# A change to a kernel

A Trainium2 kernel in raw Bass. Each change is traced through the code before it is run; then its result is given, and at the end why.

## The inputs

The reference program's inputs, by name, type and shape:

~~~text
L0_attn_x: float32 [8, 1024, 256]
L0_attn_Wg: float32 [4, 256, 256]
L0_attn_bg: float32 [4, 256]
L0_attn_Wv: float32 [4, 256, 256]
L0_attn_bv: float32 [4, 256]
L0_attn_Wd: float32 [4, 256, 256]
L0_attn_bd: float32 [4, 256]
L0_attn_gate_W: float32 [256, 4]
L0_ffn_ln_g: float32 [256]
L0_ffn_ln_b: float32 [256]
L0_ffn_bn_g: float32 [256]
L0_ffn_bn_b: float32 [256]
L0_ffn_bn_mean: float32 [256]
L0_ffn_bn_var: float32 [256]
L0_ffn_Wr: float32 [256, 8]
L0_ffn_br: float32 [8]
L0_ffn_W_down: float32 [8, 256, 64]
L0_ffn_b_down: float32 [8, 64]
L0_ffn_W_up: float32 [8, 64, 256]
L0_ffn_b_up: float32 [8, 256]
~~~

## The kernel

This version passes the check below. Parts that the changes do not touch are left out, as marked.

~~~python
from collections import namedtuple
from contextlib import ExitStack
import concourse.bass as bass
from concourse import mybir
ALU = mybir.AluOpType
ACT = mybir.ActivationFunctionType
AX = mybir.AxisListType
F32 = mybir.dt.float32
F16 = mybir.dt.float16
I32 = mybir.dt.int32
P = 128
EPS = 1e-5
X_SCALE = 2.0 ** 11
W_SCALE = 2.0 ** 8
H_SCALE = 2.0 ** 6
Q_W = 1 / (X_SCALE * W_SCALE)
GATE, DECAY, VALUE = range(3)
KINDS = (GATE, DECAY, VALUE)
BANKS = 3
# ... lines 20 to 22 left out
def mixer_kernel(nc, x, Wg, bg, Wv, bv, Wd, bd, gate_W, ln_g, ln_b, bn_g, bn_b, bn_mean, bn_var,
                 Wr, br, W_down, b_down, W_up, b_up, out):
    B, S, D = x.shape
    M = Wg.shape[0]
    E, _, H = W_down.shape
    KT = D // P
    T = S // P
    C = S // CHUNK
    PLANES = M * KT
    EVAC = PLANES * 3 * C
# ... lines 33 to 35 left out
    LN_G, LN_B, BN_G, BN_B, BN_MEAN, BN_VAR = (3 * PLANES + KT * j for j in range(6))
# ... lines 37 to 40 left out
    HB = UP2 + D
    EXPERT = HB + 2
    x_t = x.rearrange("b (t p) d -> b p t d", p=P)
    out_t = out.rearrange("b (t p) d -> b p t d", p=P)
    comb_dram = nc.dram_tensor("comb_dram", [2, M * S], F32, kind="Internal").ap()
    with ExitStack() as ctx:
        def sb(name, shape, dt=F32):
            return ctx.enter_context(nc.sbuf_tensor(name, shape, dt))
        def sem(name):
            return ctx.enter_context(nc.semaphore(name))
# ... lines 51 to 64 left out
        rank_init = sb("rank_init", [P, T, M])
        order8 = sb("order8", [P, E])
        route_mul = sb("route_mul", [P, KT])
# ... lines 68 to 74 stand in the diff
        u_split = sb("u_split", [P, 2, KT, S], F16)
        uh, ul = u_split[:, 0], u_split[:, 1]
        gate_s = sb("gate_s", [P, 2, S])
        value_s = sb("value_s", [P, 2, S])
        decay_s = sb("decay_s", [P, 2, S])
        hid = sb("hid", [P, PLANES, S])
        comb_all = sb("comb_all", [P, M, S])
        carry = sb("carry", [P, PLANES])
        h32 = sb("h32", [P, S])
        up_in1 = sb("up_in1", [P, S], F16)
# ... lines 85 to 101 stand in the diff
        chosen = sb("chosen", [P, T, M])
        chosen_logit = sb("chosen_logit", [P, T, M])
        pair_sum = sb("pair_sum", [P, T])
        margin = sb("margin", [P, T, M])
# ... lines 106 to 112 left out
        r1 = sb("r1", [P, 8])
        index = sb("index", [P, 1], I32)
        ps_main = ctx.enter_context(nc.psum_tensor("ps_main", [P, BANKS, CHUNK], F32))
        ps_aux = ctx.enter_context(nc.psum_tensor("ps_aux", [P, 4, CHUNK], F32))
# ... lines 117 to 122 left out
        ps_tok = ps_aux[:].rearrange("p b (a d) -> p (b a) d", a=2)
# ... lines 124 to 134 left out
        main_read = sem("main_read")
        decay_ready = sem("decay_ready")
        input_ready = sem("input_ready")
        scanned = sem("scanned")
        carried = sem("carried")
        weighed = sem("weighed")
        x_loaded = [sem(f"x_loaded{c}") for c in range(C)]
        x_link = sem("x_link")
        x_root_in, x_root, x_scaled = sem("x_root_in"), sem("x_root"), sem("x_scaled")
        x_normed = sem("x_normed")
        x_turned = sem("x_turned")
        xh_ready, xl_ready = sem("xh_ready"), sem("xl_ready")
        gates_done, mix_link, margin_ready = sem("gates_done"), sem("mix_link"), sem("margin_ready")
        share_ready, comb_ready, comb_turned = sem("share_ready"), sem("comb_ready"), sem("comb_turned")
# ... lines 149 to 158 stand in the diff
        index_seen, expert_loaded = sem("index_seen"), sem("expert_loaded")
        down_done, hp_ready = sem("down_done"), sem("hp_ready")
        h_ready, hh_ready = sem("h_ready"), sem("hh_ready")
# ... lines 162 to 170 stand in the diff
            run(turn(0, 0), turn(0, 1), None)
            with eng.Fori(0, B // 2 - 1) as j:
# ... lines 173 to 179 left out
        def chunks(c):
            return range(C) if c is None else (c,)
        def tokens(c):
            return slice(0, S) if c is None else chunk(c)
        def tiles(c):
            return range(T) if c is None else range(c * T // C, (c + 1) * T // C)
        def span(c):
            return slice(tiles(c)[0], tiles(c)[-1] + 1)
        def units(c):
            return C if c is None else 1
        def done(b, c=None):
            return C * b.n + (C if c is None else c + 1)
        def pieces(b):
            if b.cut:
                return [Piece(PLANES * c + p, p, c) for c in range(C) for p in range(PLANES)]
            return [Piece(p, p, None) for p in range(PLANES)]
        def banks(b):
# ... lines 197 to 209 stand in the diff
            def load_x_chunk(b, c):
# ... lines 211 to 219 stand in the diff
                             ).then_inc(w_loaded[m][kind], 16)
# ... lines 221 to 223 left out
            def load_comb(nx, m):
                sp.dma_start(comb_all[:, m, :],
                             comb_dram[nx.par, m * S:(m + 1) * S].rearrange("(a s) -> a s", a=1)
                             .broadcast_to([P, S])).then_inc(comb_loaded[m], 16)
            def save_comb(nx):
                sp.wait_ge(comb_copied, nx.n + 1)
                sp.dma_start(comb_dram[nx.par].rearrange("(r p) -> r p", p=P), comb_rows[:]
                             ).then_inc(comb_saved, 16)
                sp.wait_ge(comb_saved, 16 * nx.n + 16)
            def load_expert(pv):
                sp.wait_ge(index_ready, 2 * pv.n + 2)
                sp.sem_inc(index_seen, 1)
                e = sp.value_load(index[0:1, 0:1], min_val=0, max_val=E - 1)
# ... lines 237 to 249 stand in the diff
            load_matrix(0, DECAY)
# ... lines 251 to 260 left out
            for a in range(2):
                sp.dma_start(vec_rows[row:row + E, a * H:(a + 1) * H], b_down).then_inc(vecs_loaded, 16)
# ... lines 263 to 277 left out
            for m in (2, 3):
                sp.wait_ge(w_hi_ready, 3 * (m - 1))
                sp.wait_ge(w_lo_ready, 3 * (m - 1))
                load_mixer(m)
# ... lines 282 to 305 stand in the diff
                for part in range(2 * C):
# ... lines 307 to 313 stand in the diff
            pool.memset(ident[:], 0.0).then_inc(ident_zero, 1)
# ... lines 315 to 319 left out
            for m in range(M):
                pool.memset(rank_init[:, :, m], float(M - 1 - m)).then_inc(pool_consts, 1)
            for e in range(E):
                pool.memset(order8[:, e:e + 1], float(E - e)).then_inc(pool_consts, 1)
            def power(key, ready, rooted, b, c=None):
                pool.wait_ge(ready, done(b, c))
                pool.tensor_tensor(root[key][:, span(c)], root_in[key][:, span(c)], neg_half[:, span(c)],
                                   ALU.pow).then_inc(rooted, units(c))
            pool.wait_ge(pool_consts, 2 + M + E)
            for c in range(C):
                power("x", x_root_in, x_root, Batch(0, 0, False), c)
# ... lines 331 to 368 stand in the diff
                    power("y", y_root_in, y_root, bt, c)
            iterations(pool, run, last)
        @block.scalar
        def _(act):
            first = Batch(0, 0, False)
# ... lines 374 to 378 left out
            def high_x(nx, c=None):
                for cc in chunks(c):
                    for k in range(KT):
                        act.wait_ge(x_turned, KT * C * nx.n + KT * cc + k + 1)
                        act.activation(xh[:, nx.par, k, chunk(cc)], ps_aux[:, KT * cc + k], ACT.Copy
                                       ).then_inc(xh_ready, 1)
# ... lines 385 to 407 left out
            def high_u(pv, c=None):
                for cc in chunks(c):
                    for k in range(KT):
                        act.wait_ge(u_turned, KT * C * pv.n + KT * cc + k + 1)
                        act.activation(uh[:, k, chunk(cc)], ps_aux[:, KT * cc + k], ACT.Copy,
                                       accum_out=u_sums[:, k, cc:cc + 1]).then_inc(uh_ready, 1)
            def router_sigmoids(pv):
                act.wait_ge(delta_ready, pv.n + 1)
                act.activation(r8[:, 1], r8[:, 0], ACT.Sigmoid)
                act.activation(r8[:, 2], r8[:, 0], ACT.Sigmoid, scale=-1.0).then_inc(sig_ready, 1)
            def hidden_part(pv, c):
                act.wait_ge(down_done, done(pv, c))
                act.activation(h32[H:P, chunk(c)], ps_aux[H:P, 2 + c], ACT.Identity,
                               bias=expert[H:P, HB:HB + 2].bitcast(F32), scale=Q_W * H_SCALE).then_inc(hp_ready, 1)
            def high_h(pv, c):
                act.wait_ge(h_ready, done(pv, c))
                act.activation(up_in1[0:H, chunk(c)], h32[0:H, chunk(c)], ACT.Relu).then_inc(hh_ready, 1)
            act.wait_ge(pool_consts, 2 + M + E)
            act.activation(share[:, 0, 0:1], ones[:, 0:1], ACT.Sigmoid)
            mixer_high(0)
            high_x(first, 0)
            act.wait_ge(gw_loaded, 16)
# ... lines 430 to 464 stand in the diff
                        router_sigmoids(pv)
                    if i in (33, 34):
                        hidden_part(pv, i - 33)
# ... lines 468 to 479 stand in the diff
                for c in range(C):
                    hidden_part(bt, c)
# ... lines 482 to 488 stand in the diff
            def linker(sem_, base, unit=1):
                count = [0]
                def link(ins):
                    count[0] += unit
                    ins.then_inc(sem_, unit)
                    dve.wait_ge(sem_, base + count[0])
# ... lines 495 to 511 stand in the diff
                                         w_hi[:, 3 * m + kind], ALU.mult, ALU.subtract).then_inc(w_lo_ready, 1)
            def mixer_low(m):
                for kind in KINDS:
                    low_matrix(m, kind)
# ... lines 516 to 546 stand in the diff
                        dve.wait_ge(xh_ready, KT * C * nx.n + KT * cc + k + 1)
                        dve.tensor_tensor(xl[:, nx.par, k, chunk(cc)], ps_aux[:, KT * cc + k],
                                          xh[:, nx.par, k, chunk(cc)], ALU.subtract).then_inc(xl_ready, 1)
            def rank_mixers(nx):
# ... lines 551 to 556 left out
                for d in range(1, M):
                    n = M - d
                    ins = dve.tensor_tensor(b[:, :, at:at + n], logit[:, :, 0:n], logit[:, :, d:M], ALU.is_ge)
# ... lines 560 to 583 left out
            def scan(bt, pc, first):
# ... lines 585 to 594 left out
                dve.tensor_tensor_scan(states(pc), staged(decay_s, pc, pc.c), staged(value_s, pc, pc.c), start,
                                       ALU.mult, ALU.add).then_inc(scanned, 1)
            def weigh(bt, pc):
                m, half = divmod(pc.plane, KT)
                dve.wait_ge(scanned, PLANES * bt.n + pc.q + 1)
# ... lines 600 to 602 left out
                if pc.c == 0:
                    dve.tensor_copy(carry[:, pc.plane:pc.plane + 1], src[:, CHUNK - 1:CHUNK]).then_inc(carried, 1)
# ... lines 605 to 634 stand in the diff
                        dve.wait_ge(uh_ready, KT * C * pv.n + KT * cc + k + 1)
                        dve.tensor_tensor(ul[:, k, chunk(cc)], ps_aux[:, KT * cc + k], uh[:, k, chunk(cc)],
                                          ALU.subtract).then_inc(ul_ready, 1)
# ... lines 638 to 646 left out
            def route_logits(pv):
# ... lines 648 to 651 left out
                dve.tensor_scalar(r8[:, 0], r8[:, 3], r1[:, 0:1], None, ALU.subtract).then_inc(delta_ready, 1)
            def route_pick(pv):
                link = linker(route_link, ROUTE_LINKS * pv.n + 6)
                dve.wait_ge(sig_ready, pv.n + 1)
                link(dve.reciprocal(r8[:, 4], r8[:, 2]))
                link(dve.tensor_tensor(r8[:, 5], r8[:, 4], r8[:, 1], ALU.mult))
                link(dve.tensor_reduce(r1[:, 1:2], r8[:, 5], AX.X, ALU.add))
                link(dve.reciprocal(r1[:, 2:3], r1[:, 1:2]))
                link(dve.tensor_scalar(r8[:, 6], r8[:, 5], r1[:, 2:3], None, ALU.mult))
                link(dve.tensor_reduce(r1[:, 3:4], r8[:, 6], AX.X, ALU.max))
                link(dve.scalar_tensor_tensor(r8[:, 7], r8[:, 6], r1[:, 3:4], order8[:], ALU.is_equal, ALU.mult))
# ... lines 663 to 669 stand in the diff
                                         ALU.mult, ALU.add).then_inc(h_ready, 1)
            def low_h(pv, c=None):
                for cc in chunks(c):
                    dve.wait_ge(hh_ready, done(pv, cc))
                dve.tensor_copy(up_in2[0:H, tokens(c)], up_in1[0:H, tokens(c)])
                dve.scalar_tensor_tensor(up_in1[H:P, tokens(c)], h32[0:H, tokens(c)], 0.0, up_in1[0:H, tokens(c)],
# ... lines 676 to 710 stand in the diff
                    ins.then_inc(out_ready, C)
            first = Batch(0, 0, False)
            dve.memset(up_in2[H:P, :], 0.0)
# ... lines 714 to 723 stand in the diff
            low_matrix(0, VALUE)
            low_x(first, 1)
            dve.wait_ge(gw_hi_ready, 1)
            dve.scalar_tensor_tensor(gw[:, :, 1], gw_stage[:], W_SCALE, gw[:, :, 0], ALU.mult, ALU.subtract
                                     ).then_inc(gw_lo_ready, 1)
            dve.wait_ge(pool_consts, 2 + M + E)
            def prepare_router(link):
# ... lines 731 to 733 left out
                dve.tensor_scalar(small[:, 0], v["var"], EPS, None, ALU.add).then_inc(bn_root_in, 1)
# ... lines 735 to 750 left out
            def prepare_up(link):
                up1 = experts[:, :, UP1:UP2]
                up2 = experts[:, :, UP2:HB]
                link(dve.tensor_scalar(up1, up_stage, W_SCALE, None, ALU.mult))
                dve.scalar_tensor_tensor(up2[0:H], up_stage[0:H], W_SCALE, up1[0:H], ALU.mult, ALU.subtract
                                         ).then_inc(experts_ready, 1)
            def prepare_up_biases(link):
                up2 = experts[:, :, UP2:HB]
                for row in (64, 96):
                    r = slice(row, row + 1)
                    ins = dve.tensor_scalar(up2[r], up_bias_stage[r], W_SCALE, None, ALU.mult)
                    if row == 64:
                        ins.then_inc(experts_ready, 1)
                link(ins)
                dve.scalar_tensor_tensor(up2[r], up_bias_stage[r], W_SCALE, up2[r], ALU.mult, ALU.subtract
                                         ).then_inc(experts_ready, 1)
            def prepare_hidden_biases(link):
                dve.wait_ge(bias_turned, 1)
# ... lines 769 to 780 stand in the diff
                    mixer_low(1)
                    rank_mixers(bt)
# ... lines 783 to 785 left out
                    for row in (64, 96):
                        dve.memset(up_in2[row:row + 1, :], H_SCALE).then_inc(consts, 1)
# ... lines 788 to 793 left out
# ... lines 794 to 843 stand in the diff
                piece(bt, pcs[0])
                residual(pv)
# ... lines 846 to 852 stand in the diff
                piece(bt, pcs[6])
# ... lines 854 to 864 left out
                piece(bt, pcs[11])
                scale_y(pv)
                for q in (12, 13):
# ... lines 868 to 874 stand in the diff
                t_moments(bt, 0)
# ... lines 876 to 882 stand in the diff
                route_logits(bt)
                route_pick(bt)
# ... lines 885 to 896 left out
        def _(pe):
            def turn_rows(ready, c):
                for cc in chunks(c):
                    for k in range(KT):
                        for t in tiles(cc):
                            ins = pe.transpose(ps_aux[:, KT * cc + k, tile(t % (T // C))],
# ... lines 903 to 922 left out
            def product(bt, i, bank, first):
# ... lines 924 to 934 left out
                for k in range(KT):
                    for w, v in ((w_hi, xh), (w_lo, xh), (w_hi, xl)):
                        ins = pe.matmul(ps_main[:, i % BANKS], w[:, 3 * m + kind, k, half * P:(half + 1) * P],
                                        v[:, bt.par, k, chunk(c)], start=(n == 0), stop=(n == 3 * KT - 1))
                        n += 1
                ins.then_inc(main_filled, 1)
            def turn_plane(pv, p, c=None):
                m, k = divmod(p, KT)
                pe.wait_ge(weighed, PLANES * pv.n + PLANES * (c or 0) + p + 1)
                for t in tiles(c):
                    ins = pe.matmul(ps_tok[:, t, k * P:(k + 1) * P], hid[:, p, tile(t)], ident[:],
                                    is_transpose=True, start=(p == 0 and t % 2 == 0), stop=(m == M - 1),
# ... lines 947 to 956 stand in the diff
                    pe.wait_ge(u_first_ready, 1)
                else:
                    pe.wait_ge(u_ready, C * pv.n + units(c))
# ... lines 960 to 963 left out
            def down(pv):
                pe.wait_ge(expert_loaded, 16 * pv.n + 16)
                pe.wait_ge(ul_ready, KT * C * (pv.n + 1))
                for c in range(C):
                    i = 0
                    for k in range(KT):
                        for v in (uh, ul):
                            ins = pe.matmul(ps_aux[:, 2 + c], expert[:, 2 * k * H:(2 * k + 2) * H],
# ... lines 972 to 974 left out
            def up(pv, c=None):
                pe.wait_ge(up_in_ready, done(pv, c))
                for t in tiles(c):
                    pe.matmul(ps_tok[:, t], up_in1[:, tile(t)], expert[:, UP1:UP2], start=True, stop=False)
                    ins = pe.matmul(ps_tok[:, t], up_in2[:, tile(t)], expert[:, UP2:HB], start=False, stop=True)
# ... lines 980 to 983 left out
            def hidden_bias():
# ... lines 985 to 988 left out
                for e in range(E):
                    for k in range(KT):
                        ins = pe.matmul(ps_bias[:, e:e + 1], down_stage[:, e, k], vecs[:, LN_B + k:LN_B + k + 1],
                                        start=(k == 0), stop=(k == KT - 1))
                ins.then_inc(bias_turned, 1)
            def run(bt, nx, pv):
                for i, bank in enumerate(banks(bt)):
                    if not pv:
# ... lines 997 to 1006 left out
# ... lines 1007 to 1036 stand in the diff
                        route(pv)
                    if i == 34:
                        down(pv)
# ... lines 1040 to 1049 stand in the diff
                route(bt)
# ... lines 1051 to 1073 left out
~~~

## The check

Each version is built for the chip and then run in the instruction-level simulator with its race detector on. The run must end, and the outputs must be finite and agree with the reference within bounds. A version can fail by a data race, a semaphore race, a deadlock, NaN or inf, wrong values, a read of memory that it has not written, or a refusal by the build. The simulator fills memory that was never written with NaN and refuses most reads of bytes that still belong to an earlier tile.

## Change 1, to the kernel above

~~~diff
--- before.py
+++ after.py
@@ -68,7 +68,7 @@
         route_add = sb("route_add", [P, KT])
         small = sb("small", [P, 8, KT])
         x_in = sb("x_in", [P, 2, T, D])
-        resid = sb("resid", [P, T, D])
+        resid = sb("resid", [P, 2, T, D])
         normed = sb("normed", [P, T, D])
         xh = sb("xh", [P, 2, KT, S], F16)
         xl = sb("xl", [P, 2, KT, S], F16)
@@ -85,17 +85,13 @@
         up_in2 = sb("up_in2", [P, S], F16)
         down_stage = u_split[:].bitcast(F32).rearrange("p a k (e j) -> p (a k e) j", j=P).rearrange(
             "p (e k) j -> p e k j", k=KT)
-        up_stage = resid[:]
+        up_stage = resid[:, 1]
         up_bias_stage = hid[:, 6:8].rearrange("p a (e j) -> p (a e) j", j=D)
         stats = {k: sb("stats_" + k, [P, T, 6]) for k in "xaty"}
-        moments = {k: sb("moments_" + k, [P, 5, T]) for k in "xaty"}
+        moments = {k: sb("moments_" + k, [P, 4, T]) for k in "xaty"}
         root_in = {k: sb("root_in_" + k, [P, T]) for k in "xaty"}
         root = {k: sb("root_" + k, [P, T]) for k in "xaty"}
-        mul_by = {k: sb("mul_by_" + k, [P, T]) for k in "xty"}
-        mean = {k: sb("mean_" + k, [P, T]) for k in "xt"}
-        shift_t = sb("shift_t", [P, T])
-        add_y = sb("add_y", [P, T])
-        shift_a = sb("shift_a", [P, T])
+        shift = {k: sb("shift_" + k, [P, T]) for k in "xaty"}
         logit = sb("logit", [P, T, M])
         beats = sb("beats", [P, 6, T])
         rank = sb("rank", [P, T, M])
@@ -149,10 +145,10 @@
         comb_copied, comb_saved = sem("comb_copied"), sem("comb_saved")
         comb_loaded = [sem(f"comb_loaded{m}") for m in range(M)]
         a_turned, a_link, a_root_in, a_root = sem("a_turned"), sem("a_link"), sem("a_root_in"), sem("a_root")
-        t_free, t_ready, t_link = sem("t_free"), sem("t_ready"), sem("t_link")
+        resid_loaded, t_ready, t_link = sem("resid_loaded"), sem("t_ready"), sem("t_link")
         t_root_in, t_root, t_scaled, u_ready, u_turned = (
             sem("t_root_in"), sem("t_root"), sem("t_scaled"), sem("u_ready"), sem("u_turned"))
-        t_factor, u_first_ready = sem("t_factor"), sem("u_first_ready")
+        u_first_ready = sem("u_first_ready")
         uh_ready, ul_ready = sem("uh_ready"), sem("ul_ready")
         route_link, z_ready, route_done = sem("route_link"), sem("z_ready"), sem("route_done")
         delta_ready, sig_ready, index_ready = sem("delta_ready"), sem("sig_ready"), sem("index_ready")
@@ -162,9 +158,9 @@
         up_in_ready, up_done = sem("up_in_ready"), sem("up_done")
         y_link, y_root_in, y_root, out_link = sem("y_link"), sem("y_root_in"), sem("y_root"), sem("out_link")
         y_scaled = sem("y_scaled")
-        y_used, y_normed = sem("y_used"), sem("y_normed")
+        y_normed = sem("y_normed")
         out_ready, out_stored = sem("out_ready"), sem("out_stored")
-        MIX_LINKS, ROUTE_LINKS, STAT_LINKS, OUT_LINKS = 12, 13, 4, 2
+        MIX_LINKS, ROUTE_LINKS, STAT_LINKS, OUT_LINKS = 12, 14, 3, 1
         def iterations(eng, run, last):
             def turn(j, r):
                 return Batch(2 * j + r, r % 2, False)
@@ -197,13 +193,13 @@
             return [(pc, c, kind) for pc in pieces(b) for c in chunks(pc.c) for kind in KINDS]
         def banks_before(pc):
             return 3 * pc.q * (C if pc.c is None else 1)
-        y_rows = x_in[:, 0]
+        late_rows = x_in[:, 0]
         def staged(buf, pc, c):
             return buf[:, pc.q % 2, tokens(c) if pc.c is None else chunk(pc.q // 2 % 2)]
         def states(pc):
             return hid[:, pc.plane, tokens(pc.c)]
         def t_rows(b):
-            return x_in[:, b.par] if b.cut else resid
+            return resid[:, b.par]
         block = ctx.enter_context(nc.Block())
         @block.sync
         def _(sp):
@@ -211,9 +207,6 @@
                 sp.dma_start(x_in[:, b.par, span(c)],
                              x_t[bass.ds(b.n, 1), :, span(c)].rearrange("a p t d -> p (a t) d")
                              ).then_inc(x_loaded[c], 16)
-            def load_x(b):
-                for c in range(C):
-                    load_x_chunk(b, c)
             def load_matrix(m, kind):
                 w = {GATE: Wg, DECAY: Wd, VALUE: Wv}[kind]
                 sp.dma_start(w_stage[:, m % 2, kind], w[m].rearrange("(k p) e -> p k e", p=P)
@@ -237,13 +230,17 @@
                 sp.dma_start(expert[:].bitcast(I32),
                              experts[:].bitcast(I32)[:, bass.ds(e, 1), :].rearrange("p a c -> p (a c)")
                              ).then_inc(expert_loaded, 16)
+            def load_resid(bt):
+                sp.wait_ge(out_stored, 16 * bt.n)
+                sp.dma_start(resid[:, bt.par], x_t[bass.ds(bt.n, 1)].rearrange("a p t d -> p (a t) d")
+                             ).then_inc(resid_loaded, 16)
             def store(pv):
                 sp.wait_ge(out_ready, done(pv))
-                sp.dma_start(out_t[bass.ds(pv.n, 1)].rearrange("a p t d -> p (a t) d"), resid[:]
+                sp.dma_start(out_t[bass.ds(pv.n, 1)].rearrange("a p t d -> p (a t) d"), resid[:, pv.par]
                              ).then_inc(out_stored, 16)
             first = Batch(0, 0, False)
-            sp.sem_inc(t_free, 1)
-            sp.sem_inc(y_used, 1)
+            sp.sem_inc(y_normed, 1)
+            sp.sem_inc(out_stored, 16)
             load_x_chunk(first, 0)
             load_matrix(0, GATE)
             load_x_chunk(first, 1)
@@ -282,24 +279,20 @@
             save_comb(first)
             for m in range(M):
                 load_comb(first, m)
+            sp.dma_start(resid[:, 0], x_t[0]).then_inc(resid_loaded, 16)
             def run(bt, nx, pv):
                 if pv:
-                    sp.wait_ge(t_ready, done(pv))
-                load_x(nx)
-                if pv:
                     sp.wait_ge(experts_ready, 6)
+                    load_resid(bt)
                     load_expert(pv)
                 save_comb(nx)
-                for m in range(M - 1):
+                for m in range(M):
                     sp.wait_ge(weighed, PLANES * bt.n + KT * (m + 1))
                     load_comb(nx, m)
                 if pv:
                     store(pv)
-                    sp.wait_ge(out_stored, 16 * pv.n + 16)
-                    sp.sem_inc(t_free, 1)
-                sp.wait_ge(weighed, PLANES * bt.n + PLANES)
-                load_comb(nx, M - 1)
             def last(bt, pv):
+                load_resid(bt)
                 load_expert(pv)
                 load_expert(bt)
                 store(pv)
@@ -307,7 +300,7 @@
                     sp.wait_ge(out_ready, C * bt.n + part + 1)
                     s = slice(part * T // (2 * C), (part + 1) * T // (2 * C))
                     sp.dma_start(out_t[bt.n, :, s], t_rows(bt)[:, s]).then_inc(out_stored, 16)
-                sp.wait_ge(out_stored, 16 * (B - 1 + 2 * C))
+                sp.wait_ge(out_stored, 16 * (B + 2 * C))
             iterations(sp, run, last)
         @block.gpsimd
         def _(pool):
@@ -331,38 +324,22 @@
             def bn_power():
                 pool.wait_ge(bn_root_in, 1)
                 pool.tensor_tensor(small[:, 1], small[:, 0], neg_half[:, 0:KT], ALU.pow).then_inc(bn_root, 1)
-            def multiply(bt, pc):
-                pool.wait_ge(main_read, EVAC * bt.n + banks_before(pc) + 3 * len(chunks(pc.c)))
-                v = staged(value_s, pc, pc.c)
-                pool.tensor_tensor(v, staged(gate_s, pc, pc.c), v, ALU.mult).then_inc(input_ready, 1)
             def run(bt, nx, pv):
-                pcs = pieces(bt)
-                for p in range(PLANES):
-                    if p == 1:
-                        if pv:
-                            power("a", a_root_in, a_root, pv)
-                        else:
-                            bn_power()
-                    if p == 2 and pv:
-                        power("t", t_root_in, t_root, pv)
-                    if p == 3:
-                        power("x", x_root_in, x_root, nx)
-                    multiply(bt, pcs[p])
-                    if p == 6 and pv:
-                        power("y", y_root_in, y_root, pv)
+                if not pv:
+                    bn_power()
+                power("x", x_root_in, x_root, nx)
+                if pv:
+                    power("a", a_root_in, a_root, pv)
+                if pv:
+                    power("t", t_root_in, t_root, pv)
+                if pv:
+                    power("y", y_root_in, y_root, pv)
             def last(bt, pv):
-                pcs = pieces(bt)
-                for pc in pcs[:-1]:
-                    if pc.q == 2:
-                        power("a", a_root_in, a_root, pv)
-                    multiply(bt, pc)
-                    if pc.q == 3:
-                        power("t", t_root_in, t_root, pv)
-                    if pc.q == 14:
-                        power("a", a_root_in, a_root, bt, 0)
-                    if pc.q == 11:
-                        power("y", y_root_in, y_root, pv)
-                power("a", a_root_in, a_root, bt, 1)
+                power("a", a_root_in, a_root, pv)
+                power("t", t_root_in, t_root, pv)
+                power("y", y_root_in, y_root, pv)
+                for c in range(C):
+                    power("a", a_root_in, a_root, bt, c)
                 for c in range(C):
                     power("t", t_root_in, t_root, bt, c)
                 for c in range(C):
@@ -430,35 +407,64 @@
             act.activation(gw[:, :, 0], gw_stage[:], ACT.Copy, scale=W_SCALE).then_inc(gw_hi_ready, 1)
             high_x(first, 1)
             act.wait_ge(vecs_ready, 1)
+            def load_x(nx):
+                for c in range(C):
+                    act.dma_start(x_in[:, nx.par, span(c)],
+                                  x_t[bass.ds(nx.n, 1), :, span(c)].rearrange("a p t d -> p (a t) d")
+                                  ).then_inc(x_loaded[c], 16)
+            def normalise(key, rows, ts, ready, count):
+                for t in ts:
+                    ins = act.activation(normed[:, t], rows[:, t], ACT.Identity, bias=shift[key][:, t:t + 1],
+                                         scale=root[key][:, t:t + 1])
+                if ts[-1] in (T - 1, T // C - 1) and count:
+                    ins.then_inc(ready, count)
+            def normalise_t(pv, ts):
+                act.wait_ge(t_scaled, done(pv))
+                normalise("t", t_rows(pv), ts, u_ready, C if ts[-1] == T - 1 else 0)
+            def normalise_x(nx, ts):
+                act.wait_ge(x_scaled, done(nx))
+                normalise("x", x_in[:, nx.par], ts, x_normed, C if ts[-1] == T - 1 else 0)
+            def scale_rows(b, ts, rows):
+                for t in ts:
+                    act.activation(rows[:, t], ps_tok[:, t], ACT.Identity, bias=shift["y"][:, t:t + 1],
+                                   scale=root["y"][:, t:t + 1]).then_inc(y_normed, 1)
             def run(bt, nx, pv):
                 for i, bank in enumerate(banks(bt)):
+                    if i == 1:
+                        load_x(nx)
                     if pv:
-                        if i in (24, 25):
-                            high_u(pv, i - 24)
-                        if i == 29:
+                        if i in (17, 18):
+                            normalise_t(pv, tiles(i - 17))
+                        if i in (21, 22):
+                            high_u(pv, i - 21)
+                        if i == 26:
                             router_sigmoids(pv)
-                        if i in (37, 38):
-                            hidden_part(pv, i - 37)
-                        if i in (39, 40):
-                            high_h(pv, i - 39)
+                        if i in (30, 31):
+                            hidden_part(pv, i - 30)
+                        if i in (32, 33):
+                            high_h(pv, i - 32)
+                        if i == 45:
+                            act.wait_ge(y_scaled, pv.n + 1)
+                        if i >= 45:
+                            scale_rows(pv, {45: (0, 1), 46: (2, 3, 4), 47: (5, 6, 7)}[i], normed)
                     elif i == 8:
                         shares(bt)
                     elif i in (3, 9, 15):
                         mixer_high(1 + (i - 3) // 6)
-                    if i in (33, 34):
-                        high_x(nx, i - 33)
-                    if i == 40:
+                    if i in (23, 24):
+                        normalise_x(nx, tiles(i - 23))
+                    if i in (27, 28):
+                        high_x(nx, i - 27)
+                    if i == 38:
                         shares(nx)
                     evacuate(bt, i, bank, pv is None)
-            def scale_rows(ts):
-                for t in ts:
-                    act.activation(y_rows[:, t], ps_tok[:, t], ACT.Identity, bias=add_y[:, t:t + 1],
-                                   scale=mul_by["y"][:, t:t + 1]).then_inc(y_normed, 1)
             def last(bt, pv):
                 for i, bank in enumerate(banks(bt)):
+                    if i in (18, 19):
+                        normalise_t(pv, tiles(i - 18))
                     if i >= EVAC - T + 1:
                         act.wait_ge(y_scaled, pv.n + 1)
-                        scale_rows([i - (EVAC - T + 1)])
+                        scale_rows(pv, [i - (EVAC - T + 1)], late_rows)
                     if i in (23, 24):
                         high_u(pv, i - 23)
                     if i == 27:
@@ -468,12 +474,9 @@
                     if i in (34, 35):
                         high_h(pv, i - 34)
                     evacuate(bt, i, bank, False)
-                scale_rows([T - 1])
+                scale_rows(pv, [T - 1], late_rows)
                 act.wait_ge(t_scaled, done(bt, 0))
-                for t in tiles(0):
-                    ins = act.activation(normed[:, t], t_rows(bt)[:, t], ACT.Identity, bias=shift_t[:, t:t + 1],
-                                         scale=mul_by["t"][:, t:t + 1])
-                ins.then_inc(u_first_ready, 1)
+                normalise("t", t_rows(bt), tiles(0), u_first_ready, 1)
                 for c in range(C):
                     high_u(bt, c)
                 router_sigmoids(bt)
@@ -482,7 +485,7 @@
                     high_h(bt, c)
                 for c in range(C):
                     act.wait_ge(y_scaled, B + c)
-                    scale_rows(tiles(c))
+                    scale_rows(bt, tiles(c), late_rows)
             iterations(act, run, last)
         @block.vector
         def _(dve):
@@ -495,17 +498,25 @@
                 return link
             def chunk_linker(sem_, links, b, c):
                 return linker(sem_, C * links * b.n + links * (c or 0), units(c))
-            def moments_of(key, rows, link, c=None):
+            def moments_of(key, rows, link, rooted, b, c=None, eps=EPS * D, factor=1.0):
                 for t in tiles(c):
                     ins = dve.bn_stats(out=stats[key][:, t], in_=rows(t))
                 link(ins)
                 even, odd = stats[key][:, span(c), 0:3], stats[key][:, span(c), 3:6]
                 mom = moments[key][:, :, span(c)]
                 dve.tensor_tensor(mom[:, 0], even[:, :, 1], odd[:, :, 1], ALU.add)
-                dve.tensor_tensor(mom[:, 1], even[:, :, 2], odd[:, :, 2], ALU.add)
-                link(dve.tensor_tensor(mom[:, 2], even[:, :, 1], odd[:, :, 1], ALU.subtract))
-                link(dve.tensor_tensor(mom[:, 3], mom[:, 2], mom[:, 2], ALU.mult))
-                link(dve.scalar_tensor_tensor(mom[:, 4], mom[:, 3], D / 4, mom[:, 1], ALU.mult, ALU.add))
+                dve.scalar_tensor_tensor(mom[:, 2], even[:, :, 2], eps, odd[:, :, 2], ALU.add, ALU.add)
+                link(dve.tensor_tensor(mom[:, 1], even[:, :, 1], odd[:, :, 1], ALU.subtract))
+                link(dve.scalar_tensor_tensor(mom[:, 3], mom[:, 1], factor / 4, mom[:, 1], ALU.mult, ALU.mult))
+                dve.scalar_tensor_tensor(root_in[key][:, span(c)], mom[:, 2], factor / D, mom[:, 3],
+                                         ALU.mult, ALU.add).then_inc(rooted, units(c))
+            def shift_of(key, root_ready, scaled, b, c, sign=-0.5):
+                dve.wait_ge(root_ready, done(b, c))
+                s = span(c)
+                ins = dve.scalar_tensor_tensor(shift[key][:, s], moments[key][:, 0, s], sign, root[key][:, s],
+                                               ALU.mult, ALU.mult)
+                if scaled:
+                    ins.then_inc(scaled, units(c))
             def low_matrix(m, kind):
                 dve.wait_ge(w_hi_ready, 3 * m + kind + 1)
                 dve.scalar_tensor_tensor(w_lo[:, 3 * m + kind], w_stage[:, m % 2, kind], W_SCALE,
@@ -516,31 +527,18 @@
             def x_moments(nx, c=None):
                 for cc in chunks(c):
                     dve.wait_ge(x_loaded[cc], 16 * nx.n + 16)
-                moments_of("x", lambda t: x_in[:, nx.par, t], chunk_linker(x_link, STAT_LINKS, nx, c), c)
-                dve.tensor_scalar(root_in["x"][:, span(c)], moments["x"][:, 4, span(c)], 1 / D, EPS,
-                                  ALU.mult, ALU.add).then_inc(x_root_in, units(c))
-            def normalise(key, rows, root_ready, scaled, ready, b, c=None):
-                dve.wait_ge(root_ready, done(b, c))
-                s = span(c)
-                dve.tensor_scalar(mul_by[key][:, s], root[key][:, s], X_SCALE, None, ALU.mult)
-                dve.tensor_scalar(mean[key][:, s], moments[key][:, 0, s], 0.5, None, ALU.mult
-                                  ).then_inc(scaled, units(c))
+                moments_of("x", lambda t: x_in[:, nx.par, t], chunk_linker(x_link, STAT_LINKS, nx, c), x_root_in,
+                           nx, c, factor=1 / X_SCALE ** 2)
+            def normalise(key, rows, scaled, ready, b, c):
                 dve.wait_ge(scaled, done(b, c))
                 for t in tiles(c):
-                    ins = dve.tensor_scalar(normed[:, t], rows[:, t], mean[key][:, t:t + 1],
-                                            mul_by[key][:, t:t + 1], ALU.subtract, ALU.mult)
+                    ins = dve.tensor_scalar(normed[:, t], rows[:, t], root[key][:, t:t + 1],
+                                            shift[key][:, t:t + 1], ALU.mult, ALU.add)
                 ins.then_inc(ready, units(c))
-            def normalise_x(nx, c=None):
-                normalise("x", x_in[:, nx.par], x_root, x_scaled, x_normed, nx, c)
-            def normalise_t(pv, c=None):
-                normalise("t", t_rows(pv), t_root, t_scaled, u_ready, pv, c)
-            def scale_t(b, c):
-                dve.wait_ge(t_root, done(b, c))
-                s = span(c)
-                dve.tensor_scalar(mul_by["t"][:, s], root["t"][:, s], X_SCALE, None, ALU.mult).then_inc(t_factor, 1)
-                dve.wait_ge(t_factor, 1)
-                dve.scalar_tensor_tensor(shift_t[:, s], moments["t"][:, 0, s], -0.5, mul_by["t"][:, s],
-                                         ALU.mult, ALU.mult).then_inc(t_scaled, units(c))
+            def scale_x(nx, c=None):
+                shift_of("x", x_root, x_scaled, nx, c)
+            def scale_t(pv, c=None):
+                shift_of("t", t_root, t_scaled, pv, c)
             def low_x(nx, c=None):
                 for cc in chunks(c):
                     for k in range(KT):
@@ -605,30 +603,23 @@
                     dve.wait_ge(carried, pc.plane + 1)
                 dve.tensor_tensor(src, src, comb_all[:, m, tokens(pc.c)], ALU.mult).then_inc(weighed, 1)
             def multiply(bt, pc):
-                dve.wait_ge(main_read, EVAC * bt.n + banks_before(pc) + 3)
+                dve.wait_ge(main_read, EVAC * bt.n + banks_before(pc) + 3 * len(chunks(pc.c)))
                 v = staged(value_s, pc, pc.c)
                 dve.tensor_tensor(v, staged(gate_s, pc, pc.c), v, ALU.mult).then_inc(input_ready, 1)
             def a_moments(pv, c=None):
                 dve.wait_ge(a_turned, done(pv, c))
-                moments_of("a", lambda t: ps_tok[:, t], chunk_linker(a_link, STAT_LINKS, pv, c), c)
-                dve.tensor_scalar(root_in["a"][:, span(c)], moments["a"][:, 4, span(c)], 1 / D, EPS,
-                                  ALU.mult, ALU.add).then_inc(a_root_in, units(c))
+                moments_of("a", lambda t: ps_tok[:, t], chunk_linker(a_link, STAT_LINKS, pv, c), a_root_in, pv, c)
             def residual(pv, c=None):
-                dve.wait_ge(a_root, done(pv, c))
-                if not pv.cut:
-                    dve.wait_ge(t_free, pv.n + 1)
-                s = span(c)
-                dve.scalar_tensor_tensor(shift_a[:, s], moments["a"][:, 0, s], 0.5, root["a"][:, s],
-                                         ALU.mult, ALU.mult)
+                shift_of("a", a_root, None, pv, c, 0.5)
+                dve.wait_ge(resid_loaded, 16 * pv.n + 16)
                 for t in tiles(c):
                     ins = dve.scalar_tensor_tensor(t_rows(pv)[:, t], ps_tok[:, t], root["a"][:, t:t + 1],
-                                                   x_in[:, pv.par, t], ALU.mult, ALU.add)
+                                                   t_rows(pv)[:, t], ALU.mult, ALU.add)
                 ins.then_inc(t_ready, units(c))
             def t_moments(pv, c=None):
                 dve.wait_ge(t_ready, done(pv, c))
-                moments_of("t", lambda t: t_rows(pv)[:, t], chunk_linker(t_link, STAT_LINKS, pv, c), c)
-                dve.tensor_scalar(root_in["t"][:, span(c)], moments["t"][:, 4, span(c)], (1.0 + EPS) / D, EPS * EPS,
-                                  ALU.mult, ALU.add).then_inc(t_root_in, units(c))
+                moments_of("t", lambda t: t_rows(pv)[:, t], chunk_linker(t_link, STAT_LINKS, pv, c), t_root_in,
+                           pv, c, EPS * EPS * D / (1.0 + EPS), (1.0 + EPS) / X_SCALE ** 2)
             def low_u(pv, c=None):
                 for cc in chunks(c):
                     for k in range(KT):
@@ -663,7 +654,9 @@
                 dve.tensor_reduce(r1[:, 4:5], r8[:, 7], AX.X, ALU.max).then_inc(index_ready, 1)
                 dve.wait_ge(index_ready, 2 * pv.n + 1)
                 dve.tensor_scalar(index[:], r1[:, 4:5], -1.0, float(E), ALU.mult, ALU.add).then_inc(index_ready, 1)
-                dve.tensor_scalar(r1[:, 5:6], r1[:, 3:4], 1 / (H_SCALE * W_SCALE), None, ALU.mult)
+                link(dve.reciprocal(r1[:, 5:6], r1[:, 3:4]))
+                dve.scalar_tensor_tensor(r1[:, 6:7], r1[:, 5:6], EPS * D * (H_SCALE * W_SCALE) ** 2, r1[:, 5:6],
+                                         ALU.mult, ALU.mult)
             def join_h(pv, c):
                 dve.wait_ge(hp_ready, done(pv, c))
                 dve.scalar_tensor_tensor(h32[0:H, chunk(c)], ps_aux[0:H, 2 + c], Q_W * H_SCALE, h32[H:P, chunk(c)],
@@ -676,35 +669,25 @@
                                          ALU.max, ALU.subtract).then_inc(up_in_ready, units(c))
             def y_moments(pv, c=None):
                 dve.wait_ge(up_done, done(pv, c))
-                if c != 1:
-                    dve.scalar_tensor_tensor(r1[:, 6:7], r1[:, 5:6], 1 / D, r1[:, 5:6], ALU.mult, ALU.mult)
-                moments_of("y", lambda t: ps_tok[:, t], chunk_linker(y_link, STAT_LINKS, pv, c), c)
-                dve.tensor_scalar(root_in["y"][:, span(c)], moments["y"][:, 4, span(c)], r1[:, 6:7], EPS,
-                                  ALU.mult, ALU.add).then_inc(y_root_in, units(c))
+                moments_of("y", lambda t: ps_tok[:, t], chunk_linker(y_link, STAT_LINKS, pv, c), y_root_in, pv, c,
+                           r1[:, 6:7])
             def scale_y(pv, c=None):
                 link = chunk_linker(out_link, OUT_LINKS, pv, c)
                 s = span(c)
                 dve.wait_ge(y_root, done(pv, c))
-                link(dve.tensor_scalar(mul_by["y"][:, s], root["y"][:, s], r1[:, 5:6], None, ALU.mult))
-                link(dve.scalar_tensor_tensor(add_y[:, s], moments["y"][:, 0, s], -0.5, mul_by["y"][:, s],
+                link(dve.scalar_tensor_tensor(shift["y"][:, s], moments["y"][:, 0, s], -0.5, root["y"][:, s],
                                               ALU.mult, ALU.mult))
-                dve.tensor_tensor(add_y[:, s], add_y[:, s], shift_a[:, s], ALU.subtract).then_inc(y_scaled, 1)
-            def add_scaled(pv):
-                for t in range(T):
-                    ins = dve.scalar_tensor_tensor(resid[:, t], ps_tok[:, t], mul_by["y"][:, t:t + 1],
-                                                   resid[:, t], ALU.mult, ALU.add)
-                ins.then_inc(y_used, 1)
-            def shift_out(pv):
-                dve.wait_ge(y_used, pv.n + 2)
-                dve.wait_ge(y_scaled, pv.n + 1)
-                for t in range(T):
-                    ins = dve.tensor_scalar(resid[:, t], resid[:, t], add_y[:, t:t + 1], None, ALU.add)
-                ins.then_inc(out_ready, C)
+                dve.tensor_tensor(shift["y"][:, s], shift["y"][:, s], shift["a"][:, s], ALU.subtract
+                                  ).then_inc(y_scaled, 1)
+            def finish(pv):
+                dve.wait_ge(y_normed, T * (pv.n + 1) + 1)
+                rows = t_rows(pv)
+                dve.tensor_tensor(rows, normed[:], rows, ALU.add).then_inc(out_ready, C)
             def finish_late(b, c):
                 rows = t_rows(b)
                 for t in tiles(c):
-                    dve.wait_ge(y_normed, T * b.cut + t + 1)
-                    ins = dve.tensor_tensor(rows[:, t], y_rows[:, t], rows[:, t], ALU.add)
+                    dve.wait_ge(y_normed, T * b.n + t + 2)
+                    ins = dve.tensor_tensor(rows[:, t], late_rows[:, t], rows[:, t], ALU.add)
                     if b.cut and t % 2:
                         ins.then_inc(out_ready, 1)
                 if not b.cut:
@@ -714,10 +697,12 @@
             dve.memset(experts[H:P, :, UP2:HB], 0.0).then_inc(rows_zero, 1)
             x_moments(first, 0)
             low_matrix(0, GATE)
-            normalise_x(first, 0)
+            scale_x(first, 0)
+            normalise("x", x_in[:, 0], x_scaled, x_normed, first, 0)
             x_moments(first, 1)
             low_x(first, 0)
-            normalise_x(first, 1)
+            scale_x(first, 1)
+            normalise("x", x_in[:, 0], x_scaled, x_normed, first, 1)
             low_matrix(0, DECAY)
             dve.wait_ge(vecs_turned, 1)
             dve.tensor_copy(vecs[:], ps_vecs).then_inc(vecs_ready, 1)
@@ -769,12 +754,16 @@
                 link(dve.tensor_tensor(r8[:, 0], ps_bias, vecs[:, B_DOWN:B_DOWN + E], ALU.add))
                 dve.tensor_scalar(experts[:, :, HB:HB + 2].bitcast(F32).rearrange("p e a -> p (e a)"), r8[:, 0],
                                   H_SCALE, None, ALU.mult).then_inc(experts_ready, 1)
-            def piece(b, pc, first=False):
+            def piece(b, pc, first=False, between=None):
+                multiply(b, pc)
                 scan(b, pc, first)
+                if between:
+                    between()
                 weigh(b, pc)
             def run(bt, nx, pv):
                 pcs = pieces(bt)
                 if pv:
+                    x_moments(nx)
                     a_moments(pv)
                 else:
                     prep = linker(prep_link, 0)
@@ -794,50 +783,39 @@
                 else:
                     prepare_down(prep, 0)
                     mixer_low(3)
-                piece(bt, pcs[1], pv is None)
-                if pv:
-                    normalise_t(pv)
-                piece(bt, pcs[2], pv is None)
-                x_moments(nx)
+                    x_moments(nx)
+                piece(bt, pcs[1], pv is None, between=(lambda: scale_t(pv)) if pv else None)
+                piece(bt, pcs[2], pv is None, between=lambda: scale_x(nx))
                 if pv:
                     route_in(pv)
                     low_u(pv)
-                    dve.wait_ge(u_turned, KT * C * (pv.n + 1))
-                else:
-                    dve.wait_ge(x_turned, KT * C)
-                normalise_x(nx)
-                if pv:
                     route_logits(pv)
+                    route_pick(pv)
                 piece(bt, pcs[3], pv is None)
-                if pv:
-                    route_pick(pv)
                 low_x(nx)
-                piece(bt, pcs[4], pv is None)
                 if pv:
                     for c in range(C):
                         join_h(pv, c)
-                rank_mixers(nx)
+                piece(bt, pcs[4], pv is None)
                 if pv:
                     low_h(pv)
                 else:
                     prepare_down(prep, 1)
+                rank_mixers(nx)
                 piece(bt, pcs[5], pv is None)
+                if pv:
+                    y_moments(pv)
+                else:
+                    prepare_up(prep)
+                    prepare_up_biases(prep)
                 weights_of(nx)
-                if pv:
-                    y_moments(pv)
+                piece(bt, pcs[6], pv is None, between=(lambda: scale_y(pv)) if pv else None)
                 copy_weights(nx, False)
                 if not pv:
-                    prepare_up(prep)
-                    prepare_up_biases(prep)
-                piece(bt, pcs[6], pv is None)
-                if pv:
-                    scale_y(pv)
-                    add_scaled(pv)
-                else:
                     prepare_hidden_biases(prep)
                 piece(bt, pcs[7], pv is None)
                 if pv:
-                    shift_out(pv)
+                    finish(pv)
             def last(bt, pv):
                 pcs = pieces(bt)
                 a_moments(pv)
@@ -846,7 +824,7 @@
                 piece(bt, pcs[1])
                 t_moments(pv)
                 piece(bt, pcs[2])
-                normalise_t(pv)
+                scale_t(pv)
                 for q in (3, 4, 5):
                     piece(bt, pcs[q])
                 route_in(pv)
@@ -868,7 +846,6 @@
                     piece(bt, pcs[q])
                 a_moments(bt, 0)
                 piece(bt, pcs[14])
-                multiply(bt, pcs[15])
                 piece(bt, pcs[15])
                 residual(bt, 0)
                 a_moments(bt, 1)
@@ -876,7 +853,8 @@
                 residual(bt, 1)
                 scale_t(bt, 0)
                 t_moments(bt, 1)
-                normalise_t(bt, 1)
+                scale_t(bt, 1)
+                normalise("t", t_rows(bt), t_scaled, u_ready, bt, 1)
                 low_u(bt, 0)
                 route_in(bt)
                 low_u(bt, 1)
@@ -947,10 +925,11 @@
                                     skip_group_check=True)
                 if p == PLANES - 1:
                     ins.then_inc(a_turned, units(c))
+            TURNS = {0: (0, 1, 2, 3), 1: (4, 5, 6), 3: (7,)}
             def turn_planes(pv, ps, c=None):
                 for p in ps:
                     if p == 0 and not pv.cut:
-                        pe.wait_ge(y_used, pv.n + 1)
+                        pe.wait_ge(y_normed, T * pv.n + 1)
                     turn_plane(pv, p, c)
             def turn_u(pv, c=None):
                 if c == 0:
@@ -1007,30 +986,30 @@
                         if i == 20:
                             hidden_bias()
                     if pv:
-                        if i in (6, 7, 8, 9):
-                            turn_planes(pv, (2 * i - 12, 2 * i - 11))
-                        if i == 24:
+                        if i in TURNS:
+                            turn_planes(pv, TURNS[i])
+                        if i == 20:
                             turn_u(pv)
-                        if i == 28:
+                        if i == 23:
                             route(pv)
-                    if i == 32:
+                    if i == 26:
                         if pv:
                             pe.wait_ge(ul_ready, KT * C * (pv.n + 1))
                         turn_x(nx)
-                    if i == 37 and pv:
+                    if i == 30 and pv:
                         pe.wait_ge(xl_ready, KT * C * (nx.n + 1))
                         down(pv)
-                    if i == 38:
+                    if i == 31:
                         gates(nx)
-                    if i == 43 and pv:
+                    if i == 36 and pv:
                         up(pv)
-                    if i == 44:
+                    if i == 43:
                         turn_weights(nx)
                     product(bt, i, bank, pv is None)
             def last(bt, pv):
                 for i, bank in enumerate(banks(bt)):
-                    if i in (6, 7, 8, 9):
-                        turn_planes(pv, (2 * i - 12, 2 * i - 11))
+                    if i in TURNS:
+                        turn_planes(pv, TURNS[i])
                     if i == 23:
                         turn_u(pv)
                     if i == 27:
@@ -1040,10 +1019,10 @@
                     if i == 38:
                         up(pv)
                     if i == 46:
-                        pe.wait_ge(y_normed, T // C)
+                        pe.wait_ge(y_normed, T * (B - 2) + T // C + 1)
                         turn_planes(bt, range(PLANES), 0)
                     product(bt, i, bank, False)
-                pe.wait_ge(y_normed, T)
+                pe.wait_ge(y_normed, T * (B - 1) + 1)
                 turn_planes(bt, range(PLANES), 1)
                 turn_u(bt, 0)
                 turn_u(bt, 1)
~~~

### Trace

1. Hunks in order.
- `resid` gains a parity dimension; `up_stage` becomes `resid[:, 1]`. `moments` has 4 rows; `mul_by`, `mean`, `add_y`, `shift_a` and `shift_t` give way to `shift`.
- `t_free`, `t_factor` and `y_used` go; `resid_loaded` arrives. ROUTE_LINKS is 14, STAT_LINKS 3, OUT_LINKS 1.
- `late_rows` renames `y_rows`; `t_rows` is `resid[:, b.par]`.
- SP: `load_x` leaves, `load_resid` arrives, `store` reads by parity, `y_normed` gets a seed of 1 and `out_stored` a seed of 16, and the final wait changes.
- Pool: `multiply` leaves; the powers are reordered.
- ACT: issues `load_x`; runs `normalise_t`, `normalise_x` and `scale_rows` in the loop; slots move.
- DVE: new moment formulas, `shift_of`, `multiply` in every piece, `finish`, new order.
- PE: turns at slots 0, 1, 3; other slots move earlier; waits use `y_normed`.

2. Link counts. `moments_of` links bn_stats, the subtraction and the square: 3. `scale_y` links once. `route_pick` starts at base 6 with seven old links and one new reciprocal: 6+8=14. All three constants agree.

3. Algebra. For x, (M2 + EPS·D)·factor/D + diff²·factor/4 is factor·(var+EPS), and with factor 1/X_SCALE² the root carries X_SCALE. For t the constant is EPS²/X_SCALE². For y, `r1[:, 6:7]` is EPS·D·(H_SCALE·W_SCALE)²/r3², so the root equals the old `root*r5`. The sign 0.5 for a and -0.5 for y, less `shift["a"]`, match the old shifts. Values close.

4. `x_in` and `x_loaded`. Does the ACT load at slot 1 overwrite live rows? In run n it writes parity (n+1)%2, last read for batch n-1 by `x_moments` and `normalise_x`. ACT's `high_x` waited on `x_turned`, which follows `x_normed`, which follows both. The residual no longer reads `x_in`. The first 16 of `x_loaded[c]` were waited on by DVE before `high_x(first, 1)` could finish, so the ACT increments follow that wait. Closed for the printed readers.

5. `normed`. `normalise_t` at 17, 18 follows `t_scaled`, issued by DVE after the previous `finish` and the linked statistics. `normalise_x` at 23, 24 follows `high_u`, which waits for all of `u_turned`. `scale_rows` at 45 follows `high_x`, which waits on `x_turned`. Closed.

6. `y_normed`. Seed 1, then T=8 per batch (2+3+3 tiles, or 7+1 and 4+4 in `last`). PE for pv=0 waits for 1; ACT's increments for batch 0 lie behind that wait through turn, down, up and `y_scaled`. For pv=n PE waits T·n+1, all earlier rows read. `finish` waits T(n+1)+1; `finish_late` waits T·n+t+2. In `last`, slot 46 wants T(B-2)+5, reached by ACT at slot 44. Counts close.

7. Does the order deadlock? Run n: PE turns 0..3 at slot 0 and 7 at slot 3, needing only earlier `weighed` and `y_normed` values. ACT reaches slot 1 after bank 0 and issues `load_x`; DVE then passes `x_moments`, `a_moments`, piece 0. Pool's x, a, t, y is DVE's order of root inputs. ACT stops at 17 for `t_scaled`, which DVE gives inside piece 1 (banks 6..11). PE 20 wants `u_ready`, given at ACT 18. PE 23 routes, ACT 26 gives sigmoids, DVE picks before piece 3. `low_x` needs ACT 27, 28; PE 30 needs `xl_ready`; `join_h` needs ACT 30, 31, whose staging slot was freed by piece 3. `low_h` precedes PE 36. `y_moments` and `weights_of` precede PE 43; `scale_y` in piece 6 precedes ACT 45. No cycle in the printed lines.

8. `ps_tok` aliases `ps_aux`. `turn_u` writes after `u_ready`, hence after `residual` read. `turn_x` waits `ul_ready`, `down` waits `xl_ready`. The y rows stay until ACT reads at 45..47, and the next turn waits for `y_normed`. Closed.

9. `out_stored`. Seed 16. `load_resid(n)` waits 16n: the seed and stores 0..n-2. For n=2 that is 32, store 0 complete, so `resid[:, 0]` is free. Store n-1 is issued only after this wait, so one intermediate store is in flight. The end is 1+(B-1)+2C = B+2C. Closed. For n=1, `up_stage` is protected by `experts_ready` 6.

10. `resid_loaded`. Writers: `sp.dma_start(resid[:, 0], x_t[0]).then_inc(resid_loaded, 16)` before the loop, then `load_resid(bt)` in each run with `pv` and in `last`. Reader: `dve.wait_ge(resid_loaded, 16 * pv.n + 16)`. In run 1 DVE waits for 16, meaning load 0. SP in run 1 waits `experts_ready` 6 and `out_stored` 16 (the seed), then issues load 1 on the same semaphore. Does anything make load 0 complete before load 1 is issued? In run 0 SP waits for `comb_copied`, `comb_saved` and `weighed`. DVE's first wait on `resid_loaded` is in `residual(0)`, in run 1, and SP does not wait for that. No printed line makes SP wait on `resid_loaded` itself.

11. Middle trip, run n. SP waits `out_stored` 16n, which proves store n-2 and so load n-2. Load n-1 was issued in run n-1; its only consumer wait is in `residual(n-1)` in run n. SP issues load n without it. DVE then waits for 16n while load n-1 brings the count from 16(n-1) to 16n and load n from 16n to 16(n+1). `last` repeats this with B-2 and B-1.

12. Could the shared SP queue order them? "DMA: Bandwidth & Descriptors" in the Trainium skill says completion is not FIFO per issuing engine, and that two DMAs in flight on one semaphore let a later one's early engine increments fill an earlier one's count. If loads 0 and 1 were in flight together, 15 increments of load 0 and one of load 1 would let the wait for 16 pass while part of `resid[:, 0]` is not landed. `x_loaded[c]` uses one semaphore per chunk; `resid_loaded` has no split by parity, and SP does not wait on it. In practice load 0 is long done, so values would likely be right.

13. Weighing. The arithmetic, counts and engine cycle close. The likely fault is the wait on `resid_loaded`, if increments of two unordered DMAs can meet it. If so, it is structural, first met in run 1, and is a semaphore race before the possible stale read. The remaining doubt is whether the detector treats same-queue DMAs as ordered. The forecast is a semaphore race.

Verdict before the run: it fails with a semaphore race (chance of passing: 30 in 100).

### Result

The version passed the check.

## Why change 1 passed

A near version deadlocked:

~~~text
DeadlockException: Deadlock detected!
simulate(): machine quiescent with 45 timeline(s) still parked — deadlock:
  core 0 I-1613: parked on SemWait { wait: SyncWait { sync_type: semaphore, id: 128, ant_name: Some("bn_root"), wait_mode: sem_ge_imm, wait_value: Some(1), wait_reg: None }, receive_overhead_ns: 7 }
  core 0 I-323: parked on SemWait { wait: SyncWait { sync_type: semaphore, id: 142, ant_name: Some("x_root_in"), wait_mode: sem_ge_imm, wait_value: Some(4), wait_reg: None }, receive_overhead_ns: 8 }
[cut]
~~~

From that version to this one:

~~~diff
--- before.py
+++ after.py
@@ -326,9 +326,9 @@
                 pool.tensor_tensor(small[:, 1], small[:, 0], neg_half[:, 0:KT], ALU.pow).then_inc(bn_root, 1)
             def run(bt, nx, pv):
+                if not pv:
+                    bn_power()
                 power("x", x_root_in, x_root, nx)
                 if pv:
                     power("a", a_root_in, a_root, pv)
-                else:
-                    bn_power()
                 if pv:
                     power("t", t_root_in, t_root, pv)
~~~

The easiest place to break was Pool's order in the first trip, where `pv` is None. This version runs `bn_power()` before `power("x", x_root_in, x_root, nx)`. The near version reverses them. Pool then parks first on `x_root_in` at `done(nx)`; with C = 2 and `nx.n` = 1 that is 2 + 2 = 4, the message's `wait_value: Some(4)` on I-323.

DVE cannot supply it. In that trip `x_moments(nx)` stands after `mixer_low(3)`. The router preparation, whose printed line increments `bn_root_in`, is called in a line left out; the message fits a call before `x_moments(nx)`. The wait on `bn_root` is in left-out lines, but the message shows I-1613 parked on it at 1. Only `bn_power()` increments `bn_root`, and it sits behind Pool's blocked wait. The two waits close a cycle. With `bn_power()` first, Pool answers `bn_root_in`, DVE reaches `x_moments(nx)`, and the x power follows.

The rule comes from the code and the message: where their producer waits for work that sits behind one of them, an engine's blocking waits must follow the order in which the producer can meet them.

The pass shows only that the checker did not report `resid_loaded`. The Trainium skill's page "DMA: Bandwidth & Descriptors" says two DMAs in flight on one semaphore can meet an earlier wait early. Before load 1 SP waits on `comb_saved`, for a later DMA of the same queue; nothing was run on a chip.

The trace in hindsight. Steps 10 to 13 turned `dve.wait_ge(resid_loaded, 16 * pv.n + 16)` into a forecast failure. The wait on `comb_saved` that step 10 lists was not followed as an order between the loads, and it was assumed that the simulator reports two loads issued by SP on one semaphore. Step 13 named that doubt and still forecast a semaphore race. The printed code shows SP's wait on `comb_saved`, for a later DMA of the same queue, between the two loads; it does not show the checker's rule.

Step 7 is incomplete. "Pool's x, a, t, y is DVE's order of root inputs" covers trips with `pv`; "No cycle in the printed lines" was written without tracing run 0. There the order is bn, then x. The printed `if not pv: bn_power()` before the x power, `.then_inc(bn_root_in, 1)` in `prepare_router`, and `x_moments(nx)` after `mixer_low(3)` would have shown the sensitive order, though the wait on `bn_root` itself is left out.

To carry over. When one engine's service calls are regrouped, trace the first trip separately and compare its blocking waits with the producer's order. Keep a DMA hazard stated by a skill page apart from a forecast of what the simulator reports.
